# A change to a kernel

A Trainium2 kernel in Tile. Each change is traced through the code before it is run; then its result is given, and at the end why.

## The inputs

The reference program's inputs, by name, type and shape:

~~~text
L0_attn_x: float32 [8, 512, 128]
L0_attn_wq1: float32 [64, 64]
L0_attn_bq1: float32 [64]
L0_attn_wk1: float32 [64, 64]
L0_attn_bk1: float32 [64]
L0_attn_wv1: float32 [64, 64]
L0_attn_bv1: float32 [64]
L0_attn_wo1: float32 [64, 64]
L0_attn_bo1: float32 [64]
L0_attn_wq2: float32 [64, 64]
L0_attn_bq2: float32 [64]
L0_attn_wk2: float32 [64, 64]
L0_attn_bk2: float32 [64]
L0_attn_wv2: float32 [64, 64]
L0_attn_bv2: float32 [64]
L0_attn_wo2: float32 [64, 64]
L0_attn_bo2: float32 [64]
L0_attn_g1: float32 [64]
L0_attn_be1: float32 [64]
L0_attn_g2: float32 [64]
L0_attn_be2: float32 [64]
L0_attn_w_ff1: float32 [512, 128]
L0_attn_b_ff1: float32 [512]
L0_attn_w_ff2: float32 [128, 512]
L0_attn_b_ff2: float32 [128]
L0_attn_g_ff: float32 [128]
L0_attn_be_ff: float32 [128]
L0_ffn_Wg: float32 [128, 16]
L0_ffn_w1: float32 [16, 128, 512]
L0_ffn_w2: float32 [16, 512, 128]
L1_attn_Wq: float32 [128, 128]
L1_attn_Wk: float32 [128, 128]
L1_attn_Wv: float32 [128, 128]
L1_attn_Wo: float32 [128, 128]
L1_ffn_gate_w: float32 [8, 128]
L1_ffn_gate_b: float32 [8]
L1_ffn_w0: float32 [8, 256, 128]
L1_ffn_b0: float32 [8, 256]
L1_ffn_w1: float32 [8, 256, 128]
L1_ffn_b1: float32 [8, 256]
L1_ffn_w2: float32 [8, 128, 256]
L1_ffn_b2: float32 [8, 128]
~~~

## The kernel

This version passes the check below. Parts that the changes do not touch are left out, as marked.

~~~python
from contextlib import ExitStack, nullcontext
import ml_dtypes
import numpy as np
import concourse.bass as bass
import concourse.tile as tile
from concourse import mybir
from concourse.masks import make_identity
from concourse._compat import with_exitstack
F32 = mybir.dt.float32
BF16 = mybir.dt.bfloat16
I32 = mybir.dt.int32
AF = mybir.ActivationFunctionType
ALU = mybir.AluOpType
AX = mybir.AxisListType
PSUM = bass.MemoryType.PSUM
DRAM = bass.MemoryType.DRAM
P = 128
B, S, D = 8, 512, 128
T = B * S
NT = T // P
TB = S // P
DH = 64
DK = 8
NH = 16
EPS = 1e-5
DFF = 512
E0, F0 = 16, 512
CAP = T // E0
E1, H1 = 8, 256
NEG = -1.0e30
MAGIC = float(0x5F3759DF)
BLK = 256
NB = 2 * T // BLK + E1 - 1
RS = T + BLK
XW = D + 1
NSLOT = E1 * RS + E1 * BLK
PK = 3 * H1 + 4 + D
NTERM = 6
KSC = 61
LEAD = 12
LAG = 2
NQUAD = 16 * 16
_ROWS = [("bv", D), ("bo", D), ("g12", D), ("be12", D), ("bff2", D), ("gff", D), ("beff", D), ("gate_b", E1)]
_ROW_AT = {}
for _name, _n in _ROWS:
    _ROW_AT[_name] = (sum(n for _, n in _ROWS[: len(_ROW_AT)]), _n)
NROW = sum(n for _, n in _ROWS)
@with_exitstack
def recurrent_moe_kernel(ctx: ExitStack, tc: tile.TileContext, a: dict, out: bass.AP):
    nc = tc.nc
    pool = lambda name, bufs, **kw: ctx.enter_context(tc.tile_pool(name=name, bufs=bufs, **kw))
    const = pool("const", 1)
    work = pool("work", 2)
    dram = pool("dram", 1, space=DRAM)
    dram2 = pool("dram2", 2, space=DRAM)
    p_s1 = pool("p_s1", 2, space=PSUM)
    p_s2 = pool("p_s2", 3, space=PSUM)
    p_av = pool("p_av", 1, space=PSUM)
    p_pj = pool("p_pj", 2, space=PSUM)
    def bank(shape, name):
        return p_pj.tile(shape, F32, tag="pj", name=name)
    def wt(shape, name, dt=F32, tag=None, bufs=2):
        return work.tile(shape, dt, tag=tag or name, name=name, bufs=bufs)
    def ct(shape, name, dt=F32):
        return const.tile(shape, dt, name=name)
    x = ct([P, NT, D], "x")
    for b in range(B):
        nc.sync.dma_start(
            out=x[:, b * TB : (b + 1) * TB, :],
            in_=a["x"][b * S : (b + 1) * S, :].rearrange("(n p) d -> p n d", p=P),
        )
    ident = ct([P, P], "ident")
    make_identity(nc, ident)
    def load(name, shape, dt=F32):
        t = ct(shape, name, dt)
        nc.scalar.dma_start(out=t, in_=a[name])
        return t
    holt = wt([P, TB, S], "hTf", bufs=1)[:, 0:2, :].rearrange("p a b -> p (a b)")[:, 0 : S + (TB - 1) * P]
    nc.scalar.dma_start(out=holt, in_=a["holt"])
    wqkvo = [load("wqkvo0", [P, 4, P])]
    bqk = load("bqk0", [P, 2])
    wg = load("Wg", [P, E0])
    rows = ct([P, NROW], "rows")
    nc.scalar.dma_start(out=rows, in_=a["rows"].partition_broadcast(P))
    def row(name, n=TB):
        at, width = _ROW_AT[name]
        return rows[:, at : at + width].unsqueeze(1).to_broadcast([P, n, width])
    stk = []
    for i in range(2):
        q = ct([P, 8, S], f"qst{i}", BF16)
        k = ct([P, 8, S], f"kst{i}", BF16)
        stk.append((q, k))
    wqkvo.append(load("wqkvo1", [P, 4, P]))
# ... lines 94 to 98 left out
    for i in range(2):
        v = ct([P, TB, 2, 8, 32], f"vbuf{i}")
        nc.gpsimd.memset(v, 0.0)
        for c in range(2):
            nc.gpsimd.memset(v[:, :, c, :, 16 + c : 17 + c], 1.0)
        vbuf.append(v)
    before = ct([P, P], "before")
    nc.gpsimd.memset(before, 1.0)
    nc.gpsimd.affine_select(
        out=before, in_=before, pattern=[[1, P]], compare_op=ALU.is_gt, fill=0.0, base=0, channel_multiplier=-1
    )
    ones = ct([P, P], "ones")
    nc.gpsimd.memset(ones, 1.0)
    dmask = ct([P, S], "dmask")
    nc.gpsimd.memset(dmask, 0.0)
    nc.gpsimd.affine_select(
        out=dmask[:, S - P : S], in_=dmask[:, S - P : S], pattern=[[-1, P]], compare_op=ALU.is_ge, fill=NEG,
        base=0, channel_multiplier=1,
    )
    z = ct([P, NT, D], "z")
    xn = ct([P, NT, D], "xn")
    gw = ct([P, NT], "gw")
    gidx = ct([P, NT], "gidx", I32)
    w01 = ct([P, 2, NT], "w01")
    msb = [ct([P, 64], f"msb{i}") for i in range(2)]
    slots = dram.tile([2 * T, D], F32, name="slots")
    eout = dram.tile([T, D], F32, name="eout")
    slots1 = dram.tile([NSLOT, XW], F32, name="slots1")
    acc1 = dram.tile([2 * T + 2 * E1 * BLK, D], F32, name="acc1")
    scatters = {"slots": [], "slots1": [], "acc1": []}
    def scattered(name, ins):
        tc.declare_no_dep(ins.ins, group=name, reason="distinct rows")
        tc.add_to_no_dep_group(name, ins.ins)
        scatters[name].append(ins.ins)
    def behind(name, ins):
        for i in scatters[name]:
            tc.add_manual_dep(
                ins.ins, i.name, mybir.DependencyInfo(mybir.DependencyClass.Sync, mybir.DependencyReason.DATA)
            )
    first_e, last_e = 10.0, 82.0
    first_b, last_b = 16 * B + 40.0, 248.0
    def tiles(b):
        return slice(b * TB, (b + 1) * TB)
    def stats_of(srcs, name, into):
        n = len(srcs)
        mv = wt([P, n, 2], f"mv_{name}", bufs=4)
        for k, src in enumerate(srcs):
            st = wt([P, 6], "bnst", bufs=4)
            nc.vector.bn_stats(st, src)
            nc.vector.bn_aggr(mv[:, k, :], st)
            if k % 2 and k + 1 < n:
                yield
        v, y, t = (wt([P, n], f"n{c}_{name}", bufs=4 if c == "y" else 2) for c in "vyt")
        nc.gpsimd.tensor_scalar_add(v, mv[:, :, 1], EPS)
        nc.gpsimd.tensor_scalar(y.bitcast(I32), v.bitcast(I32), -0.5, MAGIC, ALU.mult, ALU.add)
        for _ in range(3):
            nc.gpsimd.tensor_mul(t, y, y)
            nc.gpsimd.tensor_mul(t, t, v)
            nc.gpsimd.tensor_scalar(t, t, -0.5, 1.5, ALU.mult, ALU.add)
            nc.gpsimd.tensor_mul(y, y, t)
        into[name] = mv, y
    def normalized(dsts, srcs, stats, eng):
        mv, rs = stats
        for k, (dst, src) in enumerate(zip(dsts, srcs)):
            eng.tensor_scalar(dst, src, mv[:, k, 0:1], rs[:, k : k + 1], ALU.subtract, ALU.mult)
            yield
    def transposes(src, name):
        pt = bank([P, S], f"pt_{name}")
        for i in range(TB):
            nc.tensor.transpose(pt[:, i * P : (i + 1) * P], src[:, i, :], ident)
        return pt
    chains, running, done = [], [], set()
    def chain(*steps):
        chains.append(list(steps))
    def spread(steps, start, end):
        n = len(steps)
        steps = [(start + (end - start) * (i + 0.5) / n, fn) for i, fn in enumerate(steps) if fn is not None]
        chain(*((t, *fn) if isinstance(fn, tuple) else (t, fn, True) for t, fn in steps))
    def light(fn):
        return (fn, False)
    def advance(entry):
        try:
            next(entry[0])
        except StopIteration:
            entry[1].pop(0)
            return False
        return True
    def start(c):
        g = c[0][1]()
        if g is None:
            c.pop(0)
            return
        entry = (g, c)
        if advance(entry):
            running.append(entry)
    def gap(time):
        running[:] = [e for e in running if advance(e)]
        heavy = 0
        while True:
            busy = [e[1] for e in running]
            ready = [c for c in chains if c and c[0][0] <= time and not any(c is x for x in busy)]
            ready = [c for c in ready if not c[0][2] or heavy == 0 or (heavy == 1 and c[0][0] < time - 1.0)]
            if not ready:
                return
            c = min(ready, key=lambda c: c[0][0])
            heavy += c[0][2]
            start(c)
    zTs, stks = {}, {}
    def prep(s):
        layer, b = divmod(s, B)
        w = wqkvo[layer]
        def inputs():
            if layer == 0:
                pt = transposes(z[:, tiles(b), :], "z")
                zT = wt([P, S], "zT")
                nc.scalar.copy(zT, pt)
            else:
                zT = z[:, tiles(b), :].rearrange("p n d -> p (n d)")
            zTs[s] = zT
            stks[s] = dram2.tile([2, NTERM, P, S], BF16, tag="stk", name="stk")
        def side(j):
# ... lines 220 to 238 left out
            d = stks[s][j]
            terms = [(0, 3, 0), (3, 2, 1), (5, 1, 2)] if j == 0 else [(0, -3, 0), (3, -2, 0), (5, -1, 0)]
            for first, n, part in terms:
                dst = d[first : first + abs(n)].rearrange("r o t -> o r t")
                if n > 0:
                    src = pc[:, part : part + 1, :].to_broadcast([P, n, S])
                else:
                    src = pc[:, 0:-n, :]
                nc.sync.dma_start(out=dst, in_=src)
        def stacks():
            for j in range(2):
                t = stk[s % 2][j]
                src = stks[s][j].rearrange("r (d h p) t -> h (r d) p t", d=DK, h=2)
                for h in range(2):
                    nc.sync.dma_start(out=t[64 * h : 64 * h + NTERM * DK], in_=src[h])
                    if b < 2:
                        nc.scalar.dma_start(
                            out=t[64 * h + NTERM * DK : 64 * h + 64], in_=a["ext"][layer, j, h]
                        )
            done.add(("stacks", s))
        def values():
            pv = bank([P, TB, 2, 8, DK], "pv")
# ... lines 261 to 265 left out
            for c in range(2):
                dst = vbuf[s % 2][:, :, c, :, c * DK : (c + 1) * DK]
                if layer == 0:
                    bias = row("bv").rearrange("p i (c t d) -> p i c t d", c=2, t=8)[:, :, c]
                    nc.vector.tensor_tensor(dst, pv[:, :, c], bias, ALU.add)
                else:
                    nc.vector.tensor_copy(dst, pv[:, :, c])
            if layer == 0:
                nc.gpsimd.tensor_add(z[:, tiles(b), :], z[:, tiles(b), :], row("bo"))
            done.add(("values", s))
        t = 16 * (s - 1)
        if s == 0:
            return [inputs, lambda: side(0), lambda: side(1), stacks, values]
        t0, t1, t2 = (-LEAD + 1.0, -LEAD + 3.0, -LEAD + 5.0) if s == 1 else (t - 7.0, t - 5.0, t - 3.0)
        chain(
            (t0, inputs, True), (t1, lambda: side(0), True), (t2, lambda: side(1), True),
            (t + 0.1, stacks, False), (t + LAG + 0.6, values, True),
        )
    def head(u, c, t):
        half, tt = divmod(t, 2)
        return half, 4 * u + 2 * tt + c
    def score1(s, u, qt, c, t):
        q, k = stk[s % 2]
        half, hp = head(u, c, t)
        assert ("stacks", s) in done
        w = (qt + 1) * P if s >= B else S
        r = slice(64 * half, 64 * half + KSC)
        ps = p_s1.tile([P, S], F32, tag="s1", name="s1")
        nc.tensor.matmul(ps[:, 0:w], q[r, hp, qt * P : (qt + 1) * P], k[r, hp, 0:w], start=True, stop=True)
        col = 32 * u + t * 8 + c * 4 + qt
        dst = msb[s % 2][:, col : col + 1]
        if s < B:
            nc.vector.tensor_reduce(out=dst, in_=ps, axis=AX.X, op=ALU.max)
        else:
            junk = wt([P, S], "junk", BF16, bufs=1)
            nc.vector.tensor_tensor_reduce(
                out=junk[:, 0:w], in0=ps[:, 0:w], in1=dmask[:, S - w : S], scale=1.0, scalar=-3.0e38,
                op0=ALU.add, op1=ALU.max, accum_out=dst,
            )
    def flush(s, u):
# ... lines 306 to 316 left out
        d = dram2.tile([3, 32, P], BF16, tag="mxd", name="mxd")
        nc.sync.dma_start(out=d.rearrange("c r t -> r c t"), in_=mp)
        for h in range(2):
            nc.sync.dma_start(
                out=q[64 * h + KSC : 64 * h + 64, 4 * u : 4 * u + 4, :],
                in_=d[:, 16 * h : 16 * h + 16, :].rearrange("c (p n) t -> c p (n t)", p=4),
            )
        done.add(("flush", s, u))
    escale = float(DK**-0.5)
    avs, ets, ons = {}, {}, {}
    def score2(s, u, kt, c, t):
        q, k = stk[s % 2]
        half, hp = head(u, c, t)
        assert ("flush", s, u) in done
        q0 = kt * P if s >= B else 0
        w = S - q0
        r = slice(64 * half, 64 * half + 64)
        if t == 0:
            ets[s, u, kt, c] = wt([P, 4, S], "et", bufs=3)
        ps = p_s2.tile([P, S], F32, tag="s2", name="s2")
        nc.tensor.matmul(ps[:, 0:w], k[r, hp, kt * P : (kt + 1) * P], q[r, hp, q0:S], start=True, stop=True)
        et = ets[s, u, kt, c]
        nc.scalar.activation(et[:, t, 0:w], ps[:, 0:w], AF.Exp, scale=escale)
        if t == 3 and s >= B:
            nc.gpsimd.affine_select(
                out=et[:, :, 0:P], in_=et[:, :, 0:P], pattern=[[0, 4], [1, P]], compare_op=ALU.is_ge, fill=0.0,
                base=0, channel_multiplier=-1,
            )
    def weigh(s, u, kt, c):
        assert ("values", s) in done
        q0 = kt * P if s >= B else 0
        w = S - q0
        if kt == 0 and c == 0:
            avs[s, u] = p_av.tile([P, S], F32, tag="av", name="av")
        av = avs[s, u]
        et = ets.pop((s, u, kt, c))
        for t in range(4):
            nc.tensor.matmul(
                av[32 * t : 32 * t + 32, q0:S], vbuf[s % 2][:, kt, c, 4 * u + t, :], et[:, t, 0:w],
                start=(kt == 0 and c == 0), stop=(kt == TB - 1 and c == 1),
            )
    ots = {}
    def gathered(s, u):
        ot = wt([P, S], "ot")
        nc.scalar.copy(ot, avs.pop((s, u)))
        ots[s, u] = ot
    def outputs(s, u):
        ot = ots.pop((s, u))
        po = bank([P, TB, 4, 32], "po")
        for i in range(TB):
            nc.tensor.transpose(po[:, i].rearrange("p t e -> p (t e)"), ot[:, i * P : (i + 1) * P], ident)
        rc = wt([P, TB, 4, 2], "rc")
        nc.vector.reciprocal(rc, po[:, :, :, 16:18])
        if u == 0:
            ons[s] = wt([P, TB, D], "on")
        on = ons[s]
        for c in range(2):
            dst = on[:, :, 64 * u : 64 * u + 64].rearrange("p i (t c d) -> p i t c d", t=4, c=2)[:, :, :, c]
            nc.vector.tensor_tensor(
                dst, po[:, :, :, c * DK : (c + 1) * DK],
                rc[:, :, :, c : c + 1].to_broadcast([P, TB, 4, DK]), ALU.mult,
            )
    onTs = {}
    def out_turned(s):
        pt = transposes(ons.pop(s), "on")
        onT = wt([P, S], "onT", tag="yT", bufs=1)
        nc.scalar.copy(onT, pt)
        onTs[s] = onT
    def projected(s):
        onT = onTs.pop(s)
        pr = bank([P, TB, D], "pr")
        for i in range(TB):
            nc.tensor.matmul(
                pr[:, i, :], onT[:, i * P : (i + 1) * P], wqkvo[s // B][:, 3, :], start=True, stop=True
            )
        return pr
    def tail_a(b):
        st = {}
        yb = z[:, tiles(b), :]
        def residual():
            pr = projected(b)
            nc.vector.tensor_tensor(yb, pr, yb, ALU.add)
        halves = [z[:, b * TB + i, m * DH : (m + 1) * DH] for i in range(TB) for m in range(2)]
        wholes = [z[:, b * TB + i, :] for i in range(TB)]
        def stats12():
            yield from stats_of(halves, "12", st)
        def norms():
            yield from normalized(halves, halves, st["12"], nc.gpsimd)
            nc.gpsimd.tensor_mul(yb, yb, row("g12"))
            yield
            nc.gpsimd.tensor_add(yb, yb, row("be12"))
        def turned():
            pt = transposes(yb, "y")
            st["yT"] = wt([P, S], "yT", bufs=1)
            nc.scalar.copy(st["yT"], pt)
            st["hT"] = wt([P, TB, S], "hTf", bufs=1)
            nc.gpsimd.tensor_add(yb, yb, row("bff2"))
        def hidden(c):
            ph = bank([P, S], "ph_f")
            nc.tensor.matmul(ph, wff1[:, c * P : (c + 1) * P], st["yT"], start=True, stop=True)
            nc.scalar.activation(st["hT"][:, c, :], ph, AF.Relu, bias=bff1[:, c : c + 1], scale=1.0)
        def back(i):
            po = bank([P, D], "po_f")
            for c in range(DFF // P):
                nc.tensor.matmul(
                    po, st["hT"][:, c, i * P : (i + 1) * P], wff2[:, c, :], start=(c == 0), stop=(c == DFF // P - 1)
                )
            nc.vector.tensor_tensor(yb[:, i, :], po, yb[:, i, :], ALU.add)
        def stats():
            yield from stats_of(wholes, "f", st)
        def norm():
            yield from normalized(wholes, wholes, st["f"], nc.gpsimd)
            nc.gpsimd.tensor_mul(yb, yb, row("gff"))
            yield
            nc.gpsimd.tensor_add(yb, yb, row("beff"))
            done.add(("tail", b))
        t = 16 * (b + 1) + LAG + 1.0
        steps = [(t + 0.4, lambda: out_turned(b), True), (t + 1.0, residual, True), (t + 1.4, stats12, False)]
        steps += [(t + 4.0, norms, False), (t + 7.0, turned, True)]
        steps += [(t + 7.6 + 0.5 * c, lambda c=c: hidden(c), True) for c in range(DFF // P)]
        steps += [(t + 9.8 + 0.5 * i, lambda i=i: back(i), True) for i in range(TB)]
        chain(*steps, (t + 11.8, stats, False), (t + 14.0, norm, False))
    run1 = ct([P, E1], "run1")
    nc.gpsimd.memset(run1, 0.0)
    rev1 = ct([P, TB, E1], "rev1")
    nc.gpsimd.iota(
        rev1, pattern=[[0, TB], [-1, E1]], base=E1, channel_multiplier=0, allow_small_or_imprecise_dtypes=True
    )
    base1 = ct([P, TB, E1], "base1")
    nc.gpsimd.iota(
        base1, pattern=[[0, TB], [RS, E1]], base=0, channel_multiplier=0, allow_small_or_imprecise_dtypes=True
    )
    def tail_b(b):
        st = {}
        yb, xb = z[:, tiles(b), :], x[:, tiles(b), :]
        def fetch():
            assert ("tail", b) in done and ("experts",) in done
            gm = wt([P, TB, D], "gm")
            for i in range(TB):
                j = b * TB + i
                nc.gpsimd.indirect_dma_start(
                    out=gm[:, i, :], out_offset=None, in_=eout,
                    in_offset=bass.IndirectOffsetOnAxis(ap=gidx[:, j : j + 1], axis=0),
                )
                yield
            st["gm"] = gm
        def gates():
            gm = st["gm"]
            th = wt([P, TB, D], "th", bufs=1)
            for i in range(TB):
                nc.scalar.activation(th[:, i, :], gm[:, i, :], AF.Tanh, scale=gw[:, b * TB + i : b * TB + i + 1])
            st["th"] = th
        def combine():
            gm, th = st["gm"], st["th"]
            nc.vector.scalar_tensor_tensor(gm, th, 1.0, gm, ALU.add, ALU.mult)
            yield
            for i in range(TB):
                j = b * TB + i
                nc.vector.scalar_tensor_tensor(gm[:, i, :], gm[:, i, :], gw[:, j : j + 1], z[:, j, :], ALU.mult, ALU.mult)
                if i % 2:
                    yield
            nc.vector.tensor_add(xb, xb, gm)
        def stats():
            xs = wt([P, 2, TB, XW], "xs", bufs=1)
            nc.gpsimd.iota(
                xs.bitcast(I32)[:, :, :, D], pattern=[[T, 2], [P, TB]], base=b * S, channel_multiplier=1
            )
            st["xs"] = xs
            yield from stats_of([x[:, b * TB + i, :] for i in range(TB)], "f", st)
        def norm():
            xs = st["xs"]
            for h in range(2):
                i = slice(2 * h, 2 * h + 2)
                mv, rs = st["f"]
                for i in (2 * h, 2 * h + 1):
                    nc.vector.tensor_scalar(
                        xs[:, 0, i, 0:D], x[:, b * TB + i, :], mv[:, i, 0:1], rs[:, i : i + 1], ALU.subtract, ALU.mult
                    )
                yield
            nc.scalar.copy(xs[:, 1, :, 0:D], xs[:, 0, :, 0:D])
        def turned():
            pt = bank([P, S], "pt_x1")
            for i in range(TB):
                nc.tensor.transpose(pt[:, i * P : (i + 1) * P], st["xs"][:, 0, i, 0:D], ident)
            nc.scalar.copy(yb.rearrange("p n d -> p (n d)"), pt)
            done.add(("input", b))
        def logits():
            pl = bank([P, TB, E1], "pl1")
# ... lines 505 to 512 left out
            for n in range(2):
                oh = hot[:, n]
                wide = lambda t: t.unsqueeze(2).to_broadcast([P, TB, E1])
                nc.vector.tensor_reduce(out=tops[:, n, :], in_=lg, axis=AX.X, op=ALU.max)
                nc.vector.tensor_tensor(oh, lg, wide(tops[:, n, :]), ALU.is_equal)
                yield
                nc.vector.tensor_mul(oh, oh, rev1)
                nc.vector.tensor_reduce(out=fst, in_=oh, axis=AX.X, op=ALU.max)
                yield
                nc.vector.tensor_tensor(oh, oh, wide(fst), ALU.is_equal)
# ... lines 523 to 558 left out
            nc.vector.tensor_copy(gi, go)
            st["gi"] = gi
        def send(n):
            for i in range(TB):
                k = n * TB + i
                scattered("slots1", nc.gpsimd.indirect_dma_start(
                    out=slots1, out_offset=bass.IndirectOffsetOnAxis(ap=st["gi"][:, k : k + 1], axis=0),
                    in_=st["xs"][:, n, i, :], in_offset=None,
                ))
                yield
            if n:
                done.add(("sent", b))
        t = max(last_e + 1.0 + 8.0 * b, 16 * (b + 1) + LAG + 17.0)
        chain(
            (t, fetch, False), (t + 2.5, gates, False), (t + 3.1, combine, False), (t + 4.2, stats, False),
            (t + 6.8, norm, False), (t + 7.6, turned, True), (t + 8.4, logits, True), (t + 10.4, places, True),
            (t + 12.6, lambda: send(0), False), (t + 13.6, lambda: send(1), False),
        )
    def expert(e):
        st = {}
        def loads():
            st["w1"] = wt([P, F0], "w1", tag="w1")
            nc.sync.dma_start(out=st["w1"], in_=a["w1"][e])
            st["w2"] = wt([P, F0 // P, D], "w2", tag="w2")
            nc.sync.dma_start(out=st["w2"], in_=a["w2"][e].rearrange("(c p) m -> p c m", p=P))
            st["xe"] = wt([P, CAP // P, D], "xe", tag="xe")
            behind("slots", nc.sync.dma_start(
                out=st["xe"], in_=slots[e * CAP : (e + 1) * CAP, :].rearrange("(n p) d -> p n d", p=P)
            ))
        def turned():
            pt = bank([P, CAP], "pt_xe")
            for i in range(CAP // P):
                nc.tensor.transpose(pt[:, i * P : (i + 1) * P], st["xe"][:, i, :], ident)
            st["xeT"] = wt([P, CAP], "xeT", tag="xeT")
            nc.vector.tensor_copy(st["xeT"], pt)
            st["hT"] = wt([P, F0 // P, CAP], "heT", tag="heT", bufs=1)
        def hidden(c):
            ph = bank([P, 2, CAP], "ph_e")
            for i in range(2):
                nc.tensor.matmul(
                    ph[:, i, :], st["w1"][:, (c + i) * P : (c + i + 1) * P], st["xeT"], start=True, stop=True
                )
            nc.scalar.activation(st["hT"][:, c : c + 2, :], ph, AF.Relu)
        def back(i):
            po = bank([P, D], "po_e")
            for c in range(F0 // P):
# ... lines 605 to 607 left out
            if i == 0:
                st["eo"] = wt([P, CAP // P, D], "eo", tag="eo")
            eo = st["eo"]
            nc.scalar.copy(eo[:, i, :], po)
            if i == CAP // P - 1:
                nc.sync.dma_start(
                    out=eout[e * CAP : (e + 1) * CAP, :].rearrange("(n p) d -> p n d", p=P), in_=eo
                )
                if e == E0 - 1:
                    done.add(("experts",))
        w = (last_e - first_e) / E0
        t = first_e + w * e
        chain((t - w * 0.7, loads, False))
        spread([turned, None, lambda: hidden(0), lambda: hidden(2), None, lambda: back(0), lambda: back(1)], t, t + w * 1.1)
    tab = {}
    nc.sync.dma_start(
        out=slots1[E1 * RS :, :].rearrange("(k r) d -> k (r d)", r=BLK), in_=a["pads"][E1:].rearrange("k r d -> k (r d)")
    )
    def in_turn():
        return tc.issue_after(tab["last"].ins) if "last" in tab else nullcontext()
    def table():
        f = lambda shape, name: wt(shape, name, tag=f"tb_{name}", bufs=1)
        steps = T // BLK
        thr = f([P, E1, steps], "thr")
        nc.gpsimd.iota(
            thr, pattern=[[0, E1], [BLK, steps]], base=0, channel_multiplier=0, allow_small_or_imprecise_dtypes=True
        )
        nc.vector.tensor_tensor(thr, run1.unsqueeze(2).to_broadcast([P, E1, steps]), thr, ALU.is_gt)
        nblk = f([P, E1], "nblk")
        nc.vector.tensor_reduce(out=nblk, in_=thr, axis=AX.X, op=ALU.add)
        cum = f([P, E1], "cum")
        nc.vector.tensor_copy(cum, nblk)
        for e in range(1, E1):
            nc.vector.tensor_add(cum[:, e : e + 1], cum[:, e : e + 1], cum[:, e - 1 : e])
        num = f([P, NB], "num")
        nc.gpsimd.iota(num, pattern=[[1, NB]], base=0, channel_multiplier=0, allow_small_or_imprecise_dtypes=True)
        past = f([P, NB, E1], "past")
        nc.vector.tensor_tensor(
            past, cum.unsqueeze(1).to_broadcast([P, NB, E1]), num.unsqueeze(2).to_broadcast([P, NB, E1]), ALU.is_le
        )
        res = f([P, 2 * NB + E1], "res")
        ex = f([P, NB], "ex")
        nc.vector.tensor_reduce(out=ex, in_=past, axis=AX.X, op=ALU.add)
        nc.vector.tensor_tensor(past, past, nblk.unsqueeze(1).to_broadcast([P, NB, E1]), ALU.mult)
        done = f([P, NB], "done")
        nc.vector.tensor_reduce(out=done, in_=past, axis=AX.X, op=ALU.add)
        nc.vector.tensor_sub(done, num, done)
        nc.vector.tensor_scalar(done, done, float(BLK), None, ALU.mult)
        nc.vector.scalar_tensor_tensor(res[:, 0:NB], ex, float(RS), done, ALU.mult, ALU.add)
        nc.vector.tensor_single_scalar(res[:, NB : 2 * NB], ex, float(E1 - 1), ALU.min)
        nc.vector.tensor_tensor(res[:, 2 * NB :], run1, base1[:, 0, :], ALU.add)
        ti = wt([P, 2 * NB + E1], "ti", I32, bufs=1)
        nc.vector.tensor_copy(ti, res)
        tab["t"] = ti
        for e in range(E1):
            with in_turn():
                at_row = nc.sync.value_load(ti[0:1, 2 * NB + e : 2 * NB + e + 1], min_val=0, max_val=NSLOT - BLK)
                tab["last"] = nc.sync.dma_start(out=slots1[bass.ds(at_row, BLK), :], in_=a["pads"][e])
                behind("slots1", tab["last"])
    def block(i):
        st = {}
        def loads():
            ti = tab["t"]
            st["x"] = wt([P, 2, XW], "xb", tag="xe")
            with in_turn():
                r = nc.sync.value_load(ti[0:1, i : i + 1], min_val=0, max_val=NSLOT - BLK)
                e = nc.sync.value_load(ti[0:1, NB + i : NB + i + 1], min_val=0, max_val=E1 - 1)
                st["w"] = xn[:, 16 + 8 * (i % 2) : 24 + 8 * (i % 2), :].rearrange("p n d -> p (n d)")[:, 0:PK]
                nc.sync.dma_start(
                    out=st["x"], in_=slots1[bass.ds(r, BLK), :].rearrange("(n p) d -> p n d", p=P)
                )
                tab["last"] = nc.sync.dma_start(
                    out=st["w"], in_=a["pack"][bass.ds(e, 1)].rearrange("o p k -> p (o k)")
                )
        def turned():
            pt = bank([P, BLK], "pt_xb")
            for n in range(2):
                nc.tensor.transpose(pt[:, n * P : (n + 1) * P], st["x"][:, n, 0:D], ident)
            st["xT"] = wt([P, BLK], "xbT", tag="xeT")
            nc.scalar.copy(st["xT"], pt)
            st["hb"] = wt([P, 2], "hb")
            nc.scalar.mul(st["hb"], st["w"][:, 3 * H1 + 2 : 3 * H1 + 4], 0.5)
            st["act"] = wt([P, 2, BLK], "act", tag="w1")
        def hidden(c):
            w = st["w"]
            ph = bank([P, 2, BLK], "ph_b")
            for j in (1, 0):
                nc.tensor.matmul(
                    ph[:, j, :], w[:, j * H1 + c * P : j * H1 + (c + 1) * P], st["xT"], start=True, stop=True
                )
            b0 = w[:, 3 * H1 + c : 3 * H1 + c + 1]
            b1 = w[:, 3 * H1 + 2 + c : 3 * H1 + 3 + c]
            both = wt([P, 2, BLK], "thb", tag="w2")
            th, h0 = both[:, 0], both[:, 1]
            nc.scalar.activation(th, ph[:, 1, :], AF.Tanh, bias=st["hb"][:, c : c + 1], scale=0.5)
            nc.scalar.activation(h0, ph[:, 0, :], AF.Identity, bias=b0, scale=1.0)
            yield
            nc.vector.scalar_tensor_tensor(h0, ph[:, 1, :], b1, h0, ALU.add, ALU.mult)
            nc.vector.scalar_tensor_tensor(st["act"][:, c, :], th, 1.0, h0, ALU.add, ALU.mult)
        def back():
            w2 = st["w"][:, 2 * H1 : 3 * H1].rearrange("p (c d) -> p c d", c=2)
            po = bank([P, 2, D], "po_b")
            for n in range(2):
                for c in range(2):
                    nc.tensor.matmul(
                        po[:, n, :], st["act"][:, c, n * P : (n + 1) * P], w2[:, c, :], start=(c == 0), stop=(c == 1)
                    )
            ob = wt([P, 2, D], "ob", tag="eo")
            b2 = st["w"][:, 3 * H1 + 4 :].unsqueeze(1).to_broadcast([P, 2, D])
            nc.vector.scalar_tensor_tensor(ob, po, 0.5, b2, ALU.mult, ALU.add)
            st["ob"] = ob
        def scatter():
            ob = st["ob"]
            for n in range(2):
                scattered("acc1", nc.gpsimd.indirect_dma_start(
                    out=acc1,
                    out_offset=bass.IndirectOffsetOnAxis(ap=st["x"].bitcast(I32)[:, n, D : D + 1], axis=0),
                    in_=ob[:, n, :], in_offset=None,
                ))
                yield
        w = (last_b - first_b) / NB
        t = first_b + w * i
        chain((t - 0.62 * w, loads, False))
        spread(
            [turned, None, lambda: hidden(0), lambda: hidden(1), None, None, back, None, light(scatter)], t, t + 1.35 * w
        )
    def stored1(b):
        pr = projected(B + b)
        nc.scalar.copy(z[:, tiles(b), :], pr)
        done.add(("kept", b))
    def finish(b):
        st = {}
        def loads():
            g = xn[:, 8 * (b % 2) : 8 * (b % 2) + 8, :].rearrange("p (m n) d -> p m n d", m=2)
            for n in range(2):
                r0 = n * T + b * S
                behind("acc1", nc.sync.dma_start(
                    out=g[:, n], in_=acc1[r0 : r0 + S, :].rearrange("(n p) d -> p n d", p=P)
                ))
            st["g"] = g
        def mix():
            g = st["g"]
            assert ("kept", b) in done
            for i in range(TB):
                j = b * TB + i
# ... lines 753 to 760 left out
        def close():
            g = st["g"]
            nc.vector.scalar_tensor_tensor(g[:, 0], g[:, 1], 1.0, g[:, 0], ALU.add, ALU.mult)
            nc.vector.scalar_tensor_tensor(g[:, 0], z[:, tiles(b), :], 0.5, g[:, 0], ALU.mult, ALU.mult)
            yield
            nc.vector.tensor_add(g[:, 0], g[:, 0], x[:, tiles(b), :])
            nc.sync.dma_start(
                out=out[b * S : (b + 1) * S, :].rearrange("(n p) d -> p n d", p=P), in_=g[:, 0]
            )
        t = max(16 * (B + b + 1) + LAG + 3.0, last_b + 3.0 + 1.2 * b)
        chain((t, loads, False), (t + 1.0, mix, False), (t + 1.8, close, False))
    st0 = {}
    def stats0(b):
        return stats_of([x[:, b * TB + i, :] for i in range(TB)], "f0", st0.setdefault(b, {}))
    def norm0(b):
        yield from normalized(
            [xn[:, b * TB + i, :] for i in range(TB)], [x[:, b * TB + i, :] for i in range(TB)], st0[b]["f0"],
            nc.vector,
        )
        nc.scalar.copy(z[:, tiles(b), 0:DH], xn[:, tiles(b), 0:DH])
        done.add(("norm0", b))
    def smooth(b):
        assert ("norm0", b) in done and ("norm0", b + 1) in done
        ph = bank([P, TB, 2, DH], "ph_holt")
        xv = xn.rearrange("p (b i) d -> p b i d", i=TB)
        for i in range(TB):
            for j in range(i + 1):
                w = holt[:, i * P : (i + 1) * P] if j == 0 else holt[:, S + (i - j) * P : S + (i - j + 1) * P]
                nc.tensor.matmul(
                    ph[:, i], w, xv[:, b : b + 2, j, 0:DH], start=(j == 0), stop=(j == i)
                )
        for k in range(2):
            nc.scalar.copy(z[:, tiles(b + k), DH:D], ph[:, :, k, :])
# ... lines 794 to 804 left out
    def wide(t):
        return t.unsqueeze(2).to_broadcast([P, NT, E0])
    def route_consts():
        nc.gpsimd.memset(runs, 1.0)
        nc.gpsimd.memset(runs[:, :, 0:1], 0.0)
        nc.gpsimd.iota(
            rev, pattern=[[0, NT], [-1, E0]], base=E0, channel_multiplier=0, allow_small_or_imprecise_dtypes=True
        )
    def turned0(b):
        pt = transposes(xn[:, tiles(b), :], "xn")
        st0["x", b] = wt([P, S], "r1")
        nc.scalar.copy(st0["x", b], pt)
    def logits0(b):
        xT = st0["x", b]
        pl = bank([P, TB, E0], "pl")
        for i in range(TB):
            nc.tensor.matmul(pl[:, i, :], xT[:, i * P : (i + 1) * P], wg, start=True, stop=True)
        nc.scalar.copy(lg[:, tiles(b), :], pl)
    small = {n: ct([P, NT], f"rt_{n}") for n in ("top", "gate", "first", "loc", "valid", "base", "go", "spare")}
    sidx = ct([P, NT], "sidx", I32)
    def route0():
# ... lines 826 to 833 left out
        nc.vector.tensor_mul(oh, oh, rev)
        nc.vector.tensor_reduce(out=first, in_=oh, axis=AX.X, op=ALU.max)
        nc.vector.tensor_tensor(oh, oh, wide(first), ALU.is_equal)
        nc.vector.tensor_reduce(out=gate, in_=sh, axis=AX.X, op=ALU.add)
# ... lines 838 to 846 left out
        nc.tensor.matmul(pin, before, oh, start=True, stop=True)
        nc.vector.tensor_tensor(sh, pin, incl.rearrange("p e j -> p j e"), ALU.add)
        nc.vector.tensor_mul(sh, sh, oh)
        nc.vector.tensor_reduce(out=loc, in_=sh, axis=AX.X, op=ALU.add)
        nc.vector.tensor_single_scalar(valid, loc, float(CAP), ALU.is_lt)
        nc.vector.scalar_tensor_tensor(gw, gate, 0.5, valid, ALU.mult, ALU.mult)
        nc.vector.tensor_scalar(base, first, -float(CAP), float(E0 * CAP), ALU.mult, ALU.add)
        nc.vector.tensor_add(go, base, loc)
        nc.vector.tensor_sub(go, go, spare)
        nc.vector.tensor_mul(go, go, valid)
        nc.vector.tensor_add(go, go, spare)
        nc.vector.tensor_copy(sidx, go)
        nc.vector.tensor_single_scalar(loc, loc, float(CAP - 1), ALU.min)
        nc.vector.tensor_add(loc, loc, base)
        nc.vector.tensor_copy(gidx, loc)
    def dispatch0(b):
        for j in range(b * TB, (b + 1) * TB):
            scattered("slots", nc.gpsimd.indirect_dma_start(
                out=slots, out_offset=bass.IndirectOffsetOnAxis(ap=sidx[:, j : j + 1], axis=0),
                in_=xn[:, j, :], in_offset=None,
            ))
    def straight(fn):
        for _ in fn() or ():
            pass
    for fn in [lambda: stats0(0), lambda: stats0(1), lambda: norm0(0), lambda: norm0(1), lambda: smooth(0), *prep(0)]:
        straight(fn)
    route_consts()
    for s in range(1, 2 * B):
        prep(s)
    for b in range(B):
        t = -LEAD + 0.8 * b
        steps = [(t - 1.6, lambda b=b: stats0(b), False), (t + 0.2, lambda b=b: norm0(b), False)] if b >= 2 else []
        chain(*steps, (t + 1.4, lambda b=b: turned0(b), True), (t + 2.0, lambda b=b: logits0(b), True))
        if b % 2 and b > 1:
            chain((t + 1.5, lambda b=b: smooth(b - 1), True))
    t = -LEAD + 8.2
    chain((t, route0, True), *((t + 0.5, lambda b=b: dispatch0(b), False) for b in range(B)))
    for s in range(2 * B):
        for u in range(2):
            chain((16 * s - LEAD + 8 * (u + 1) + 0.4, lambda s=s, u=u: flush(s, u), True))
            chain((16 * s + 8 * (u + 1) + LAG + 0.6, lambda s=s, u=u: outputs(s, u), True))
    for e in range(E0):
        expert(e)
    for b in range(B):
        tail_a(b)
        tail_b(b)
    chain((first_b - 3.0, table, False))
    for i in range(NB):
        block(i)
    for b in range(B):
        t = 16 * (B + b + 1) + LAG + 1.4
        chain((t, lambda b=b: out_turned(B + b), True), (t + 0.6, lambda b=b: stored1(b), True))
        finish(b)
    def parts(g):
        s, n = divmod(g, 16)
        u, n = divmod(n, 8)
        kt, c = divmod(n, 2)
        return s, u, kt, c
    E = mybir.EngineType
    ctx.enter_context(tc.manual_schedule(engines={E.PE, E.Activation, E.DVE, E.SP}))
    for g in range(-LEAD, NQUAD + LAG):
        for i, t in enumerate((0, 2, 1, 3)):
            if 0 <= g < NQUAD:
                score2(*parts(g), t)
            if g + LEAD < NQUAD:
                score1(*parts(g + LEAD), t)
            if i == 1 and LAG <= g:
                weigh(*parts(g - LAG))
                if (g - LAG) % 8 == 7:
                    gathered(*divmod((g - LAG) // 8, 2))
            gap(g + i / 4)
    g = float(NQUAD + LAG)
    while running or any(chains):
        gap(g)
        g += 0.25
def _holt_matrix():
# ... lines 923 to 928 left out
    for t in range(1, S):
# ... lines 930 to 934 left out
        m[t] = level
    return np.concatenate([m[:, 0:P].T, m[P:, P : 2 * P].T], axis=1).astype(np.float32)
def _extra_rows():
    bf = ml_dtypes.bfloat16
# ... lines 939 to 942 left out
    for h in range(NH):
# ... lines 944 to 953 left out
        for i in range(TB):
            e[1, 0, half, 6 + i, hp, i * P : i * P + P // 2] = 1.0
            e[1, 1, half, 6 + i, hp, i * P + P // 2 : (i + 1) * P] = -65536.0
    return e
def _pads():
    p = np.zeros((2 * E1, BLK, XW), np.float32)
    p[:, :, D] = np.arange(2 * T, 2 * T + 2 * E1 * BLK, dtype=np.int32).view(np.float32).reshape(2 * E1, BLK)
    return p
_ORDER = np.array(
    [[[8 * (t // 2) + 4 * u + 2 * (t % 2) + c for c in range(2)] for t in range(4)] for u in range(2)]
)
def _laid_out(z):
    def both(k):
        w = np.zeros((D, D), z["L0_attn_wq1"].dtype)
        for m in range(2):
            w[m * DH : (m + 1) * DH, m * DH : (m + 1) * DH] = z[f"L0_attn_{k}{m + 1}"].T
        return w
    def pair(k):
        return np.concatenate([z[f"L0_attn_{k}1"], z[f"L0_attn_{k}2"]])
# ... lines 973 to 975 left out
    def qkvo(q, k, v, o):
        return np.stack([q[:, by_feature], k[:, by_feature], v[:, by_place], o[by_output]], axis=1)
    def columns(v):
        return v.reshape(-1, P).T
# ... lines 980 to 1007 left out
def kernel(**inputs):
# ... lines 1009 to 1012 left out
    for name, v in _laid_out({k: np.asarray(v) for k, v in inputs.items()}).items():
        arrays[f"in_{name}_dram"] = v
        args[name] = nc.dram_tensor(
            f"in_{name}_dram", v.shape, mybir.dt.from_np(v.dtype), kind="ExternalInput"
        ).ap()
    out = nc.dram_tensor("out_dram", (T, D), F32, kind="ExternalOutput").ap()
# ... lines 1019 to 1023 left out
~~~

## The check

Each version is built for the chip and then run in the instruction-level simulator with its race detector on. The run must end, and the outputs must be finite and agree with the reference within bounds. A version can fail by a data race, a semaphore race, a deadlock, NaN or inf, wrong values, a read of memory that it has not written, or a refusal by the build. The simulator fills memory that was never written with NaN and refuses most reads of bytes that still belong to an earlier tile. Tile gives a tile its slot at its first write; tiles of one tag take their slots in the order in which the code first writes them, while other ready work may be reordered; a deadlock over slots is found when the kernel is built.

## Change 1, to the kernel above

~~~diff
--- before.py
+++ after.py
@@ -1,4 +1,4 @@
-from contextlib import ExitStack, nullcontext
+from contextlib import ExitStack
 import ml_dtypes
 import numpy as np
 import concourse.bass as bass
@@ -125,11 +125,14 @@
     eout = dram.tile([T, D], F32, name="eout")
     slots1 = dram.tile([NSLOT, XW], F32, name="slots1")
     acc1 = dram.tile([2 * T + 2 * E1 * BLK, D], F32, name="acc1")
+    spacer = ct([1, 1], "spacer")
     scatters = {"slots": [], "slots1": [], "acc1": []}
     def scattered(name, ins):
         tc.declare_no_dep(ins.ins, group=name, reason="distinct rows")
         tc.add_to_no_dep_group(name, ins.ins)
         scatters[name].append(ins.ins)
+        if ins.ins.engine == mybir.EngineType.Pool:
+            nc.gpsimd.memset(spacer, 0.0)
     def behind(name, ins):
         for i in scatters[name]:
             tc.add_manual_dep(
@@ -623,8 +626,6 @@
     nc.sync.dma_start(
         out=slots1[E1 * RS :, :].rearrange("(k r) d -> k (r d)", r=BLK), in_=a["pads"][E1:].rearrange("k r d -> k (r d)")
     )
-    def in_turn():
-        return tc.issue_after(tab["last"].ins) if "last" in tab else nullcontext()
     def table():
         f = lambda shape, name: wt(shape, name, tag=f"tb_{name}", bufs=1)
         steps = T // BLK
@@ -660,25 +661,20 @@
         nc.vector.tensor_copy(ti, res)
         tab["t"] = ti
         for e in range(E1):
-            with in_turn():
-                at_row = nc.sync.value_load(ti[0:1, 2 * NB + e : 2 * NB + e + 1], min_val=0, max_val=NSLOT - BLK)
-                tab["last"] = nc.sync.dma_start(out=slots1[bass.ds(at_row, BLK), :], in_=a["pads"][e])
-                behind("slots1", tab["last"])
+            at_row = nc.sync.value_load(ti[0:1, 2 * NB + e : 2 * NB + e + 1], min_val=0, max_val=NSLOT - BLK)
+            scattered("slots1", nc.sync.dma_start(out=slots1[bass.ds(at_row, BLK), :], in_=a["pads"][e]))
     def block(i):
         st = {}
         def loads():
             ti = tab["t"]
             st["x"] = wt([P, 2, XW], "xb", tag="xe")
-            with in_turn():
-                r = nc.sync.value_load(ti[0:1, i : i + 1], min_val=0, max_val=NSLOT - BLK)
-                e = nc.sync.value_load(ti[0:1, NB + i : NB + i + 1], min_val=0, max_val=E1 - 1)
-                st["w"] = xn[:, 16 + 8 * (i % 2) : 24 + 8 * (i % 2), :].rearrange("p n d -> p (n d)")[:, 0:PK]
-                nc.sync.dma_start(
-                    out=st["x"], in_=slots1[bass.ds(r, BLK), :].rearrange("(n p) d -> p n d", p=P)
-                )
-                tab["last"] = nc.sync.dma_start(
-                    out=st["w"], in_=a["pack"][bass.ds(e, 1)].rearrange("o p k -> p (o k)")
-                )
+            r = nc.sync.value_load(ti[0:1, i : i + 1], min_val=0, max_val=NSLOT - BLK)
+            e = nc.sync.value_load(ti[0:1, NB + i : NB + i + 1], min_val=0, max_val=E1 - 1)
+            behind("slots1", nc.sync.dma_start(
+                out=st["x"], in_=slots1[bass.ds(r, BLK), :].rearrange("(n p) d -> p n d", p=P)
+            ))
+            st["w"] = xn[:, 16 + 8 * (i % 2) : 24 + 8 * (i % 2), :].rearrange("p n d -> p (n d)")[:, 0:PK]
+            nc.sync.dma_start(out=st["w"], in_=a["pack"][bass.ds(e, 1)].rearrange("o p k -> p (o k)"))
         def turned():
             pt = bank([P, BLK], "pt_xb")
             for n in range(2):
@@ -902,8 +898,7 @@
         u, n = divmod(n, 8)
         kt, c = divmod(n, 2)
         return s, u, kt, c
-    E = mybir.EngineType
-    ctx.enter_context(tc.manual_schedule(engines={E.PE, E.Activation, E.DVE, E.SP}))
+    ctx.enter_context(tc.manual_schedule())
     for g in range(-LEAD, NQUAD + LAG):
         for i, t in enumerate((0, 2, 1, 3)):
             if 0 <= g < NQUAD:
~~~

### Trace

1. The hunks in order.
 - Import: `nullcontext` dropped.
 - `spacer = ct([1, 1], "spacer")`: one new tile in pool `const`.
 - `scattered`: after each Pool-issued DMA, `nc.gpsimd.memset(spacer, 0.0)`.
 - `in_turn` removed.
 - `table`: the eight pad DMAs into `slots1` leave `in_turn` and `behind`, and enter group "slots1" through `scattered`.
 - `block.loads`: no `in_turn`; the read of `slots1` into tag "xe" gains `behind("slots1", ...)`; the `st["w"]` view of `xn` moves below it.
 - Schedule: `tc.manual_schedule(engines={E.PE, E.Activation, E.DVE, E.SP})` becomes `tc.manual_schedule()`, and the local `E` goes.

2. Names. `nullcontext` was used only in `in_turn`; `tab["last"]` only in `in_turn`, `table` and `loads`; `E.` only in the schedule line. No printed line still uses them. `mybir.EngineType.Pool` is reached through the imported `mybir`. These removals leave no dangling name in the printed lines.

3. The spacer. It is an fp32 [1, 1] SBUF tile, written by a Pool memset, never read. The Trainium skill's page "GPSIMD Engine Reference" lists memset among Pool's operations. On Pool it comes right after an indirect DMA; apart from these memsets, no printed instruction names `spacer`. Memset on memset is the only overlap, same bytes, same value, same engine, and Tile tracks it. Growth is a few bytes per partition, and the total cannot be formed with the left-out tiles.

4. Do the pads overlap rows that scatters write, now that the group removes the edges? `res[:, 2 * NB :]` is `run1 + base1`, with `base1` equal to e * RS and RS = 4096 + 256 = 4352. If expert e holds n rows, pads cover e*4352 + n to e*4352 + n + 255. The rank arithmetic is in `places`, partly left out, so that scatters fill e*4352 to e*4352 + n - 1 rests on unseen lines; the base, the count and the reason "distinct rows" are consistent with it. With n at most 4096 the pad ends at e*4352 + 4351, so two experts never meet. The ids in a pad row come from `a["pads"]`, complete in DRAM from the start.

5. Does a block read wait for the pads? `behind` walks `scatters["slots1"]`. Scatters: 8 batches * 2 * 4 = 64; pads 8; so 72 edges of class Sync. `table` is chained at first_b - 3 = 165. NB = 2*4096/256 + 7 = 39, w = 80/39 = 2.05, so block 0 loads at 168 - 1.27 = 166.7, after the table has been emitted. The last batch sends at 147 + 13.6 = 160.6 on its nominal time, a few quarter steps long, so all 64 are registered by then. Every block read, i = 0, 19 and 38, carries the full list. An explicit completion wait replaces the queue order, which the Trainium skill's DMA page would not accept as data order anyway. That read is ordered.

6. Removal of `in_turn`: it added only NoSync order on SP. SP was in the manual set and still is, so `value_load` and DMA stay in code order. The `st["w"]` overlay on `xn` is an ordinary tracked access; moving its line changes no access.

7. The schedule line. The old set held PE, Activation, DVE and SP; Pool was the compute engine outside it, so Tile could move Pool work. With no set named, the call is taken to cover all engines, so Pool runs in emission order. Question: is there a tile on a single-slot tag whose first write is on Pool and is emitted ahead of a Pool read of its predecessor?

8. Pool first writes: `v`, `y`, `t` in `stats_of` have 2, 4, 2 slots. `v` and `t` are used up in that generator's last stretch; `y` lives to `normalized` or, in tail_b, to `norm`. `gm` has 2 slots. `thr` and `num` in `table` occur once. The remaining case is `xs = wt([P, 2, TB, XW], "xs", bufs=1)`, first written by `nc.gpsimd.iota(xs.bitcast(I32)[:, :, :, D], ...)` in tail_b's `stats`, and last read by `send(1)` through `in_=st["xs"][:, n, i, :]`, an indirect DMA issued on Pool.

9. Times by hand. t = max(83 + 8b, 16b + 35). b = 0: t = 83; stats 87.2, norm 89.8, turned 90.6, logits 91.4, places 93.4, send(0) 95.6, send(1) 96.6. b = 1: t = 91; fetch 91, gates 93.5, combine 94.1, stats 95.2.
 The chain of b = 1 in quarter steps: fetch starts at 91.0, yields four times and ends at 92.0. Gates run at 93.5. Combine starts at 94.25, advances at 94.5 and 94.75, ends at 95.0. Stats is light (False), so the heavy limit does not hold it; it starts at 95.25 and its first statement is the iota on the new `xs`.
 At 95.25, `send(0)` of b = 0 is not yet eligible: its time is 95.6, so the earliest gap is 95.75. `send(1)` comes from 96.75 on.

10. So Pool's emission order is: iota on xs(1), later the eight scatters that read xs(0). Could the iota take the slot early? The tag has one slot, given at the first write; xs(0) frees it only after all its accessors, the eight scatters included. The iota waits for the scatters, and the scatters stand behind the iota in Pool's fixed order. No other engine can break that: both parties are on Pool.

11. Did delays push the sends forward or the stats back? If the experts finished late, fetch would fail its assert rather than wait. The sends can only be later than their times. A late `places` (heavy) delays the sends further. So the order iota before sends holds.

12. Other pairs: b = 1 and 2, up to 5 and 6, are also 8 apart, since 83 + 8b governs up to b = 6 (131 = 131): next stats 12.2 after t against sends at 12.6 and 13.6. From b = 6 to 7 the gap is 16 (131 to 147), and the sends come first. Previously Pool was free to run ready sends ahead of the blocked iota; that freedom goes with the changed line.

13. Weighing. Spacer, pads and block reads show no fault in the printed lines. The slot cycle on `xs` is certain on any schedule that keeps Pool in code order, and is met when the kernel is built. The one uncertainty is whether the argument-less call does bind Pool. The forecast is a deadlock over the `xs` slot, at batch 1's iota.

Verdict before the run: it deadlocks (chance of passing: 8 in 100).

### Result

The version deadlocked.

~~~text
DeadlockException: Deadlock detected!
Tile xs_5707 (needed by I-5708, InstIota from kernel.py::484) is waiting for a slot of tag 'xs' (without tag= or offset=, a tile's tag is its name) of pool 'work' (bufs=1); all of that tag's slots are held by xs_5225.
Tile s1_5889 (needed by I-5890, InstMatmult from kernel.py::297) is waiting for a slot of tag 's1' (without tag= or offset=, a tile's tag is its name) of pool 'p_s1' (bufs=2); all of that tag's slots are held by s1_5868, s1_5882.
If the tiles on a line above must be live at the same time, raise bufs= for their tag or give some of them another tag.
  line 1014, in kernel: with tile.TileContext(nc) as tc:
~~~

## Trying a fix

Steps 7 to 10 found this fault: `xs_5707`, first written by iota I-5708, wants the single slot of tag `xs` that `xs_5225` holds until the sends emitted later on Pool. The `s1_5889` line is likely the stall's consequence. The repair must emit that iota behind the previous batch's sends.

~~~diff
--- before.py
+++ after.py
@@ -481,9 +481,5 @@
             nc.vector.tensor_add(xb, xb, gm)
         def stats():
-            xs = wt([P, 2, TB, XW], "xs", bufs=1)
-            nc.gpsimd.iota(
-                xs.bitcast(I32)[:, :, :, D], pattern=[[T, 2], [P, TB]], base=b * S, channel_multiplier=1
-            )
-            st["xs"] = xs
+            st["xs"] = wt([P, 2, TB, XW], "xs", bufs=1)
             yield from stats_of([x[:, b * TB + i, :] for i in range(TB)], "f", st)
         def norm():
@@ -563,4 +559,8 @@
             st["gi"] = gi
         def send(n):
+            if n == 0:
+                nc.gpsimd.iota(
+                    st["xs"].bitcast(I32)[:, :, :, D], pattern=[[T, 2], [P, TB]], base=b * S, channel_multiplier=1
+                )
             for i in range(TB):
                 k = n * TB + i
~~~

The slot is now taken by the DVE write in `norm`, for batch 1 at 98.0, after batch 0's last send at 97.5 if `places` ends in time. The iota follows at 103.75 and still fills column D before every scatter. No space is added. The margin of two quarter steps rests on the partly left-out `places`; another late Pool access could also have been hidden. Both risks look moderate. Chance of passing: 77 in 100.

The patched version passed the check.

The run confirms that the later first write of `xs` removes the slot cycle in this build; the patched version was not run on a chip. The patch cures the fault for the check and gives up no part of the change. The cause's "must emit that iota behind" holds only while `xs` has one slot and the iota and sends stay on Pool in code order. In the patch the iota does come behind the previous batch's sends. A second slot for `xs` would also break this cycle, but it needs more space and was not run. The forecast guessed at `places`, and no assert guards its margin.

## Why change 1 failed

When all of its tag's slots are held, a new tile waits until a holder is released, and release needs all of the holder's accesses. With one slot and both parties on Pool in code order, a first write emitted ahead of the holder's last reads waits for instructions queued behind itself. In the passing kernel Pool was outside the `engines=` set, so ready scatters could be placed ahead of the blocked iota.

On a chip. The build stops while the instructions are being ordered, so no program exists and nothing reaches a chip.

The trace in hindsight. Steps 9, 10 and 11 decided it, and they hold: the start at 95.25 against 95.75, and the scatters behind the iota in Pool's fixed order. Step 7 took the call without arguments to bind Pool; the result supports it. Step 5 errs in one sentence: the wait on the pads did not replace mere queue order. Before the change the pad DMAs were outside the no-dependency group, so Tile tracked the block reads of `slots1` behind them, and `behind` put the pads after the scatters. Step 4 rested on `places`, partly left out. The build-time stop did not settle it, nor the pad and block-read edges of step 5. The patched version passed with them in place, though no run tested either alone. The trace did not foresee the `s1` line, likely a knock-on effect. It named no second fault, and none showed in the patched version.

To carry over. When a change puts one more engine under code order, take each tag whose tiles are first written on that engine, and find the tiles that can hold all of the tag's slots at that first write, one of which must be released (with one slot, the tile before it). Check whether the new tile's first write is emitted before any access that this release needs, on the same engine or through a wait that leads back to it from another engine in code order.
